# A change to a kernel

A Trainium2 kernel in Tile. Each change is traced through the code before it is run; then its result is given, and at the end why.

## The inputs

From the reference program:

~~~python
kernel_name = 'mk_metaformer_d4_conv_nhwc96_8481a1'
~~~

The reference program's inputs, by name, type and shape:

~~~text
x: float32 [4, 64, 64, 96]
L0_conv_ln_gamma: float32 [96]
L0_conv_ln_beta: float32 [96]
L0_conv_W_in: float32 [96, 4896]
L0_conv_b_in: float32 [4896]
L0_conv_W_out: float32 [96, 96]
L0_conv_b_out: float32 [96]
L0_ffn_W1: float32 [384, 96]
L0_ffn_b1: float32 [384]
L0_ffn_W2: float32 [96, 384]
L0_ffn_b2: float32 [96]
L1_conv_in_proj_w: float32 [384, 96]
L1_conv_conv_w: float32 [192, 1, 3, 3]
L1_conv_conv_b: float32 [192]
L1_conv_x_proj_weight: float32 [4, 38, 192]
L1_conv_dt_projs_weight: float32 [4, 192, 6]
L1_conv_dt_projs_bias: float32 [4, 192]
L1_conv_A_logs: float32 [768, 16]
L1_conv_Ds: float32 [768]
L1_conv_out_norm_w: float32 [192]
L1_conv_out_norm_b: float32 [192]
L1_conv_out_proj_w: float32 [96, 192]
L1_ffn_W1: float32 [384, 96]
L1_ffn_b1: float32 [384]
L1_ffn_W2: float32 [96, 384]
L1_ffn_b2: float32 [96]
L2_conv_in_proj_w: float32 [384, 96]
L2_conv_conv_w: float32 [192, 1, 3, 3]
L2_conv_conv_b: float32 [192]
L2_conv_x_proj_weight: float32 [4, 38, 192]
L2_conv_dt_projs_weight: float32 [4, 192, 6]
L2_conv_dt_projs_bias: float32 [4, 192]
L2_conv_A_logs: float32 [768, 16]
L2_conv_Ds: float32 [768]
L2_conv_out_norm_w: float32 [192]
L2_conv_out_norm_b: float32 [192]
L2_conv_out_proj_w: float32 [96, 192]
L2_ffn_W1: float32 [384, 96]
L2_ffn_b1: float32 [384]
L2_ffn_W2: float32 [96, 384]
L2_ffn_b2: float32 [96]
L3_conv_in_proj_w: float32 [384, 96]
L3_conv_conv_w: float32 [192, 1, 3, 3]
L3_conv_conv_b: float32 [192]
L3_conv_x_proj_w: float32 [4, 38, 192]
L3_conv_dt_w: float32 [4, 192, 6]
L3_conv_dt_b: float32 [4, 192]
L3_conv_A_logs: float32 [768, 16]
L3_conv_Ds: float32 [768]
L3_conv_ln_g: float32 [192]
L3_conv_ln_b: float32 [192]
L3_conv_out_proj_w: float32 [96, 192]
L3_ffn_W1: float32 [384, 96]
L3_ffn_b1: float32 [384]
L3_ffn_W2: float32 [96, 384]
L3_ffn_b2: float32 [96]
~~~

## The kernel

This version passes the check below. Parts that the changes do not touch are left out, as marked.

~~~python
from contextlib import ExitStack
import numpy as np
import concourse.bass as bass
import concourse.tile as tile
from concourse import mybir
from concourse._compat import with_exitstack
from concourse.masks import make_identity
F32 = mybir.dt.float32
F16 = mybir.dt.float16
BF16 = mybir.dt.bfloat16
F8 = mybir.dt.float8e5
AF = mybir.ActivationFunctionType
ALU = mybir.AluOpType
NB = 4
HW = 64
L = HW * HW
C = 96
NS = 16
DI = 192
R = 6
HID = 4 * C
T = 1024
MM = 512
G = MM // 128
NSTRIP = L // MM
SR = MM // HW
NSEG = L // T
PAD = HW + 2
CHUNKS = (((0, 0), (64, 1)), ((64, 0), (0, 1)), ((128, 0), (128, 1)))
NB3 = 96
NC2 = 2 * NS
XPW = NB3 + 2 * R
W_IN = 0
W_OUT = W_IN + 6 * 128
W_CW = W_OUT + 2 * C
W_CB = W_CW + 9 + 6
W_DTB = W_CB + 2
W_AL = W_DTB + 6
W_DS = W_AL + 6 * NS
W_LN = W_DS + 6
W_XP = W_LN + 4
W_SSM = W_XP + 6 * XPW
LG, LQ = C // 32, NS // 4
LT = LG * LQ
# ... lines 45 to 52 left out
F_N = F_B2 + C
FILL = 1536
ON_POOL = (4, 12)
def columns(lhs, rhs, place):
    n = int(np.prod(rhs.shape[1:])) * (4 if rhs.dtype == F32 else 1)
    if place is None:
        return n
    rows, cols = lhs.shape[0], int(np.prod(lhs.shape[1:]))
    return n / (max(1, 128 // max(rows, 32)) * max(1, 128 // max(cols, 32)))
class InOrder:
    def __init__(self, tc, engine):
        self.tc, self.engine, self.last = tc, engine, None
        self.columns = 0
    def __getattr__(self, name):
        f = getattr(self.engine, name)
        def call(*a, **k):
            ins = f(*a, **k).ins
            if name == "matmul":
                self.columns += columns(a[1], a[2], k.get("tile_position"))
            elif name == "transpose":
                self.columns += columns(a[1], a[2], None)
            if self.last is not None:
                self.tc.add_manual_dep(
                    ins,
                    self.last,
                    mybir.DependencyInfo(mybir.DependencyClass.NoSync, mybir.DependencyReason.DATA),
                    reason="in order",
                )
            self.last = ins.name
        return call
class Chain:
    def __init__(self, gen, need=False):
        self.gen, self.need, self.done = gen, need, False
@with_exitstack
def metaformer(ctx: ExitStack, tc: tile.TileContext, x, l0_ab, l0_rest, ssm, ffn, out):
    nc = tc.nc
    pe, act, dve, pool, sp = (
        InOrder(tc, e) for e in (nc.tensor, nc.scalar, nc.vector, nc.gpsimd, nc.sync)
    )
    pools = {
        n: ctx.enter_context(tc.tile_pool(name=f"sb{n}", bufs=n)) for n in (1, 2, 3, 4, 5, 6, 13)
    }
    dram = ctx.enter_context(tc.tile_pool(name="dram", bufs=6, space=bass.MemoryType.DRAM))
    pbc = ctx.enter_context(tc.tile_pool(name="pbc", bufs=2, space=bass.MemoryType.PSUM))
    def sb(bufs, tag, shape, dtype=F32):
        return pools[bufs].tile(shape, dtype, tag=tag, name=tag)
    def const(name, shape, dtype=F32):
        return pools[1].tile(shape, dtype, name=name)
    wides = []
    def wide():
        return wides[0].tile([128, T], F32, tag="bc", name="bc")
    banks = {"free": 2, "back": 0, "pool": pbc}
    def bank(name):
        banks["free"] -= 1
        return banks["pool"].tile([128, MM], F32, tag="ps", name=name)
    def release():
        banks["back"] += 1
    def settle():
        banks["free"] += banks["back"]
        banks["back"] = 0
    def pump(chain):
        if chain is None or chain.done:
            return False
        if callable(chain.need):
            if not chain.need():
                return False
        elif chain.need and banks["free"] < 1:
            return False
        try:
            chain.need = next(chain.gen)
        except StopIteration:
            chain.done = True
        return True
    def drain(chain, others=lambda: None, until=lambda: False):
        while chain is not None and not chain.done and not until():
            if not pump(chain):
                others()
            settle()
    ident = const("ident", [128, 128])
    make_identity(nc, ident)
    twice = const("twice", [128, 128])
    for k in range(2):
        p = slice(64 * k, 64 * k + 64)
        dve.tensor_copy(twice[p, 0:64], ident[p, p])
        dve.tensor_copy(twice[p, 64:128], ident[p, p])
    stacked = twice[:, 0:64]
    mod32 = sb(3, "h", [NB3, 32])
    dve.tensor_tensor(mod32, ident[0:NB3, 0:32], ident[0:NB3, 32:64], ALU.add)
    dve.tensor_tensor(mod32, mod32, ident[0:NB3, 64:96], ALU.add)
    sel = const("sel", [NB3, NS, 128], BF16)
    for n in range(NS):
        for k in range(2):
            at = NS * k + n
            dve.tensor_copy(
                sel[:, n, 64 * k : 64 * k + 64], mod32[:, at : at + 1].to_broadcast([NB3, 64])
            )
    nothing = const("nothing", [NB3, 128], BF16)
    pool.memset(nothing, 0.0)
    fold = const("fold", [128, 32])
    dve.tensor_tensor(fold, ident[:, 0:32], ident[:, 32:64], ALU.add)
    dve.tensor_tensor(fold, fold, ident[:, 64:96], ALU.add)
    dve.tensor_tensor(fold, fold, ident[:, 96:128], ALU.add)
    ones = const("ones", [128, 1])
    pool.memset(ones, 1.0)
    minus = const("minus", [128, 1])
    pool.memset(minus, -1.0)
    small = {}
    for i, e in enumerate((1e-5, 1e-6)):
        small[e] = const(f"small{i}", [128, 1])
        pool.memset(small[e], e)
    ffw = []
    for layer in range(4):
        raw = sb(3, "da", [128, F_N])
        sp.dma_start(out=raw, in_=ffn[layer])
        w1 = const(f"w1_{layer}", [C, HID], F8)
        dve.tensor_copy(w1, raw[0:C, 0:HID], saturate=False)
        w2 = const(f"w2_{layer}", [128, 3, C], F8)
        dve.tensor_copy(w2, raw[:, F_W2:F_B1].rearrange("p (h c) -> p h c", h=3), saturate=False)
        b8 = sb(3, "h", [128, 3 + C], F8)
        dve.tensor_copy(b8, raw[:, F_B1:F_N], saturate=False)
        b = const(f"b_{layer}", [128, 3 + C])
        dve.tensor_copy(b, b8)
        ffw.append((w1, w2, b))
    class Norm:
        def __init__(self):
            t = sb(13, "norm", [128, 3, G])
            self.v, self.r, self.nm = (t[:, i, :] for i in range(3))
            self.known = False
        def measure(self, src, width, e):
            st = sb(5, "st", [128, G, 6])
            mv = sb(5, "mv", [128, G, 2])
            for g in range(G):
                dve.bn_stats(st[:, g, :], src[:, g, 0:width])
                if g % 2:
                    yield
            for g in range(G):
                dve.bn_aggr(mv[:, g, :], st[:, g, :])
            yield
            act.activation(self.v, mv[:, :, 1], AF.Identity, bias=small[e])
            act.activation(self.nm, mv[:, :, 0], AF.Copy, scale=-1.0)
            pending.append(self)
        def settle(self):
            act.activation(self.r, self.r, AF.Exp, scale=-0.5)
            yield
            refine(self.r, self.v)
            pool.tensor_tensor(self.nm, self.nm, self.r, ALU.mult)
    pending = []
    def logarithms():
        for n in pending:
            act.activation(n.r, n.v, AF.Ln)
            n.known = True
        pending.clear()
    def refine(r, v):
        t = sb(5, "t", [128, G])
        pool.tensor_tensor(t, r, r, ALU.mult)
        pool.tensor_tensor(t, t, v, ALU.mult)
        pool.tensor_scalar(t, t, -0.5, 1.5, ALU.mult, ALU.add)
        pool.tensor_tensor(r, r, t, ALU.mult)
    def normalise(dst, src, width, r, nm):
        for g in range(G):
            act.activation(
                dst[:, g, 0:width],
                src[:, g, 0:width],
                AF.Identity,
                bias=nm[:, g : g + 1],
                scale=r[:, g : g + 1],
            )
    def transpose_strip(ps, src, lo, hi):
        for g in range(G):
            pe.transpose(ps[0 : hi - lo, 128 * g : 128 * g + 128], src[:, g, lo:hi], ident)
    def tokens(d, s):
        return d[s * MM : (s + 1) * MM, :].rearrange("(g p) c -> p g c", p=128)
    class Weights:
        def __init__(self, layer):
            self.layer, self.xp = layer, None
            self.w = sb(2, "w", [128, W_XP])
            sp.dma_start(out=self.w, in_=ssm[layer - 1, :, 0:W_XP])
        def derive(self):
            w = self.w
            self.decay = sb(2, "decay", [128, 6 * NS])
            act.activation(self.decay, w[:, W_AL:W_DS], AF.Exp)
            dve.tensor_scalar(self.decay, self.decay, -1.0, None, ALU.mult)
            skip = sb(2, "skip", [128, 3])
            dve.tensor_tensor(skip, w[:, W_DS : W_DS + 3], w[:, W_DS + 3 : W_DS + 6], ALU.add)
            self.skip = sb(2, "skipd", [128, 3, 64])
            for c in range(3):
                dve.tensor_scalar(self.skip[:, c, :], stacked, skip[:, c : c + 1], None, ALU.mult)
        def load_xp(self):
            if self.xp is None:
                self.xp = sb(1, "xp", [128, 6 * XPW])
                sp.dma_start(out=self.xp, in_=ssm[self.layer - 1, :, W_XP:W_SSM])
        def derive_taps(self, some):
            if 0 in some:
                self.lo = sb(1, "tap_lo", [128, 9, 128])
                self.hi = sb(1, "tap_hi", [128, 6, 128])
            for t in some:
                src, dst = (ident, self.lo[:, t, :]) if t < 9 else (twice, self.hi[:, t - 9, :])
                act.activation(dst, src, AF.Copy, scale=self.w[:, W_CW + t : W_CW + t + 1])
    weights = {}
    class Image:
        pass
    def join_orders(im, s, hold):
        yr, yc = hold["in"].pop(s)
        if s + 1 < NSTRIP:
            load_y(im, s + 1, hold)
        cols_a, part_c = hold["cols"]
        yt = sb(2, "yt", [128, G, DI])
        def join(ps, g):
            t0, r0 = 128 * g, SR * s + 2 * g
            o, hi = ps[:, g % 2, 0:128], ps[:, g % 2, 128:DI]
            pe.matmul(o, yr[:, t0 : t0 + 128], ident, start=True, stop=False)
            for r in range(2):
                v = cols_a.rearrange("p (c r) -> p r c", r=HW)[:, r0 + r, :]
                pe.matmul(o[64 * r : 64 * r + 64], v, ident, start=False, stop=True)
            yield
            pe.matmul(hi, yc[:, t0 : t0 + 128], ident[0:64, 0:64], start=True, stop=False)
            for r in range(2):
                for k in range(2):
                    p = slice(64 * k, 64 * k + 64)
                    v = part_c.rearrange("p (c r) -> p r c", r=HW)[p, r0 + r, :]
                    q = 64 * r + 32 * k
                    pe.matmul(
                        hi[q : q + 32], v, ident[p, p], start=False, stop=True, tile_position=(64 * k, q)
                    )
        for pair in range(2):
# ... lines 278 to 281 left out
            yield
            act.copy(yt[:, 2 * pair : 2 * pair + 2, :], ps)
            release()
            yield pair == 0
# ... lines 286 to 289 left out
    def mixer_out(im, layer, s, hold):
# ... lines 291 to 299 left out
        for i, (a, b, z) in enumerate(((0, 128, zl), (128, 192, zh))):
# ... lines 301 to 312 left out
            for v, z, m in ((g[0], zl, 128), (g[1], zh, 64)):
                pool.tensor_tensor(v[0:m], v[0:m], z[0:m], ALU.mult)
                yield
        yield True
        ps = bank("out_proj")
        for q in range(G):
            t = slice(128 * q, 128 * q + 128)
            o = ps[:, C * q : C * q + C]
            pe.matmul(o, g[0][:, t], w[:, W_OUT : W_OUT + C], start=True, stop=False)
            pe.matmul(o, g[1][0:64, t], w[0:64, W_OUT + C : W_OUT + 2 * C], start=False, stop=True)
            yield
        yield
        x1 = sb(2, "x1", [128, G, C])
        dve.tensor_tensor(x1, xr, ps[:, 0 : G * C].rearrange("p (g c) -> p g c", g=G), ALU.add)
        release()
        yield
# ... lines 329 to 331 left out
    def load_x(im, s):
        xr = sb(2, "xr", [128, G, C])
        sp.dma_start(out=xr, in_=tokens(im.x, s))
        return xr
    def load_y(im, s, hold):
        t = slice(s * MM, (s + 1) * MM)
        yr, yc = sb(3, "pad0", [128, MM]), sb(3, "pad1", [64, MM])
        sp.dma_start(out=yc, in_=im.y[2, 0:64, t])
        sp.dma_start(out=yr[0:64], in_=im.y[0, 0:64, t])
        sp.dma_start(out=yr[64:128], in_=im.y[1, 0:64, t])
        hold["in"][s] = yr, yc
    def load_z(im, s):
        t = slice(s * MM, (s + 1) * MM)
        zl, zh = sb(2, "zl", [128, MM]), sb(2, "zh", [64, MM])
        sp.dma_start(out=zl, in_=im.z[0:128, t])
        sp.dma_start(out=zh, in_=im.z[128:DI, t])
        return zl, zh, load_x(im, s)
    def measure_x(im, s, hold):
        x1 = load_x(im, s)
        yield
        yield
        norm = Norm()
        yield from norm.measure(x1, C, 1e-5)
        hold["x", s] = x1, norm
    def feed_forward(im, layer, s, hold, dst):
# ... lines 357 to 364 left out
        ps = bank("ff_xt")
# ... lines 366 to 369 left out
        xq = sb(1, "xq", [C, MM], F8)
        dve.tensor_copy(xq, ps[0:C], saturate=False)
        release()
        yield True
# ... lines 374 to 390 left out
        ps = bank("ff_y")
# ... lines 392 to 427 left out
        ps = bank("in_xt")
# ... lines 429 to 433 left out
    def project_in(im, layer, s, hold):
        w, xt = weights[layer].w, hold["xt"]
        pads = [sb(3, f"pad{i}", [128, SR + 2, PAD]) for i in range(2)]
        before = hold["pads"].get(s - 1)
# ... lines 438 to 447 left out
        for i, p in enumerate(pads):
# ... lines 449 to 452 left out
            v = ps.rearrange("p (h w) -> p h w", w=HW)
            m = 128 if i == 0 else 64
            act.copy(p[0:m, 1 : 1 + SR, inner], v[0:m])
            if i == 1:
                act.copy(p[64:128, 0:SR, inner], v[64:128])
            if before is not None:
                act.copy(before[i][0:m, SR + 1, inner], v[0:m, 0, :])
                act.copy(p[0:m, 0, inner], before[i][0:m, SR, inner])
            release()
        zs = []
        for i, m in ((0, 128), (1, 64)):
            yield True
            o = W_IN + 256 + 128 * i
            ps = bank("z")
            pe.matmul(ps[0:m], w[0:C, o : o + m], xt, start=True, stop=True)
            yield
            z = sb(2, "zl" if i == 0 else "zh", [m, MM])
            act.copy(z, ps[0:m])
            release()
            zs.append(z)
        hold["z"][s] = zs
    def take_in(im, layer, s, hold):
        yield from normalise_in(im, s, hold)
        yield
        yield from project_in(im, layer, s, hold)
    def gate_z(im, s, hold):
        if s < NSTRIP:
            for z in hold["z"][s]:
                act.activation(z, z, AF.Silu)
    def store_z(im, s, hold):
        if s < NSTRIP:
            t = slice(s * MM, (s + 1) * MM)
            for z, a in zip(hold["z"].pop(s), (0, 128)):
                sp.dma_start(out=im.z[a : a + z.shape[0], t], in_=z)
    def convolve(im, layer, s, hold):
# ... lines 488 to 496 left out
        for i, group in enumerate(groups):
            ps = bank("conv")
            for at, (lhs, rhs) in enumerate(group):
                pe.matmul(ps, lhs, rhs, start=at == 0, stop=at == len(group) - 1)
                yield
            v = sb(1, f"u{i}", [128, MM])
            act.copy(v, ps)
            release()
            yield i == 0
# ... lines 506 to 511 left out
        store_z(im, s + 1, hold)
        t = slice(s * MM, (s + 1) * MM)
        cols_a, part_c = hold["cols"]
        sp.dma_start(out=im.u[0, 0:64, t], in_=raw[0][0:64])
        sp.dma_start(out=im.u[1, 0:64, t], in_=raw[0][64:128])
        sp.dma_start(out=im.u[2, 0:64, t], in_=raw[1][0:64])
        for p, src, dst, c0, nc_ in (
            (slice(0, 128), raw[0], cols_a, 0, HW),
            (slice(0, 64), raw[1], part_c, 0, HW // 2),
            (slice(64, 128), raw[1], part_c, HW // 2, HW // 2),
        ):
            pool.tensor_copy(
# ... lines 524 to 537 left out
    def between(im, layer, dst=None):
        hold = {"in": {}, "pads": {}, "z": {}}
        new = dram.tile([L, C], F32, tag="x", name="x") if dst is None else dst
        def columns():
            return sb(1, "cols_a", [128, L]), sb(1, "part_c", [128, L // 2])
        def first():
            if layer:
                cols_a, part_c = hold["cols"] = columns()
                sp.dma_start(out=cols_a[0:64], in_=im.y[1, 64:128, :])
                sp.dma_start(out=cols_a[64:128], in_=im.y[0, 64:128, :])
# ... lines 548 to 552 left out
                load_y(im, 0, hold)
            for _ in range(9 if layer else 3):
                yield
        yield [Chain(first())]
        done = {"y": 0, "x": 0, "end": 0}
        def joins():
            for s in range(NSTRIP):
                yield lambda: done["x"] > s - 2
                yield True
                yield from join_orders(im, s, hold)
                done["y"] += 1
        def mixers():
            for s in range(NSTRIP):
                yield lambda: done["end"] > s - 2 and (
                    layer == 0 or (done["y"] > s and hold["y", s][1].known)
                )
                if layer:
                    yield from mixer_out(im, layer, s, hold)
                else:
                    yield from measure_x(im, s, hold)
                done["x"] += 1
        def feeds():
            for s in range(NSTRIP):
                yield lambda: done["x"] > s and hold["x", s][1].known
                yield from feed_forward(im, layer, s, hold, new)
                done["end"] += 1
        yield [Chain(f()) for f in (feeds, mixers, joins)[: 3 if layer else 2]]
        if dst is not None:
            return
        def second():
            if layer + 1 not in weights:
                weights[layer + 1] = Weights(layer + 1)
                for _ in range(4):
# ... lines 586 to 591 left out
            im.u = dram.tile([3, 128, L], F32, tag="u", name="u")
            im.z = dram.tile([DI, L], F32, tag="z", name="z")
            hold["cols"] = columns()
            hold["in"][0] = load_x(im, 0)
            yield
            yield
        yield [Chain(second())]
        done = {"in": 0, "out": 0}
        def takes():
            for s in range(NSTRIP):
                yield lambda: done["out"] > s - 3
                yield from take_in(im, layer + 1, s, hold)
                done["in"] += 1
        def convolves():
            yield lambda: done["in"] > 0
            gate_z(im, 0, hold)
            yield
            yield
            store_z(im, 0, hold)
            for s in range(NSTRIP):
                yield lambda: done["in"] > min(s + 1, NSTRIP - 1)
                yield True
                yield from convolve(im, layer + 1, s, hold)
                done["out"] += 1
        yield [Chain(f()) for f in (convolves, takes)]
    class Job:
        def __init__(self, rounds, rate=1.4, patience=17):
            self.rounds, self.rate, self.credit = rounds, rate, 0.0
            self.patience, self.waited = patience, 0
            self.chains, self.done = [], False
        def step(self):
            self.credit = min(self.credit + self.rate, 3.0)
            while self.credit >= 1 and not self.done:
                self.credit -= 1
                while not self.done and all(c.done for c in self.chains):
                    if pending:
                        break
                    self.chains = next(self.rounds, None)
                    self.done = self.chains is None
                if self.done:
                    break
                if any([pump(c) for c in self.chains]) or not pending:
                    self.waited = 0
                    continue
                self.waited += 1
                if self.waited >= self.patience:
                    logarithms()
                    self.waited = 0
        def finish(self, eager=False):
            while not self.done:
                self.step()
                if eager and pending:
                    logarithms()
                settle()
    class Item:
        def __init__(self, im, layer, d, seg, chunk):
            self.im, self.layer, self.d, self.seg, self.chunk = im, layer, d, seg, chunk
            self.first, self.last = (seg == 0, seg == NSEG - 1) if d == 0 else (seg == NSEG - 1, seg == 0)
    class Segment:
        pass
    def load_segment(item):
        sg = Segment()
        t = slice(item.seg * T, (item.seg + 1) * T)
        sg.steps = False
        sg.us = [sb(4, "u", [128, T]) for _ in range(3)]
        for c in range(3):
            sp.dma_start(out=sg.us[c], in_=item.im.u[c, :, t])
        weights[item.layer].load_xp()
        sg.bs = sb(2, "bs", [NB3, T], BF16)
        sg.cs = dram.tile([2 * NC2, T], F32, tag="cs", name="cs")
        return sg
    def prepare_segment(item, sg):
        xp = weights[item.layer].xp
        rows = sg.rows = sb(1, "rows", [128, T])
        for k in range(2):
            cols = slice(k * MM, (k + 1) * MM)
            ps = bank("x_proj")
            for c in range(3):
                o = (3 * item.d + c) * XPW
                pe.matmul(
                    ps[0:XPW], xp[:, o : o + XPW], sg.us[c][:, cols], start=c == 0, stop=c == 2
                )
                if c:
                    yield
            bs = sg.bs[:, cols]
            act.copy(rows[0:XPW, cols], ps[0:XPW])
            sg.steps = k == 1
            act.copy(bs[0:32], ps[0:32])
            yield
            rem = rows[64:96, cols]
            dve.tensor_tensor(rem, ps[0:32], bs[0:32], ALU.subtract)
            release()
            yield
            for p in (32, 64):
                act.copy(bs[p : p + 32], rem)
            yield k == 0
        sp.dma_start(out=sg.cs, in_=rows[0 : 2 * NC2])
        pool.tensor_tensor(sg.bs[64:96], rows[64:96], sg.bs[64:96], ALU.subtract)
    def prepare_chunk(item):
        w, sg = weights[item.layer].w, item.sg
        i = 3 * item.d + item.chunk
        bias = w[:, W_DTB + i : W_DTB + i + 1]
        f = w[NB3 : NB3 + 2 * R, W_IN + 128 * i : W_IN + 128 * (i + 1)]
        delta, du = sb(2, "delta", [128, T]), sb(2, "du", [128, T])
        for k in range(2):
            cols = slice(k * MM, (k + 1) * MM)
            ps = bank("dt_proj")
            pe.matmul(ps, f, sg.rows[NB3 : NB3 + 2 * R, cols], start=True, stop=True)
            yield
            act.activation(delta[:, cols], ps, AF.Identity, bias=bias)
            release()
            yield k == 0
        act.activation(delta, delta, AF.Softplus)
        logarithms()
        yield
        yield
        pool.tensor_tensor(du, delta, sg.us[item.chunk], ALU.mult)
        item.delta, item.du = delta, du
    def next_segment(items):
        sg = load_segment(items[0])
        for i in items:
            i.sg = sg
        yield
        yield
        yield True
        yield from prepare_segment(items[0], sg)
    def scans(stages, jobs, pac):
        items = [
            Item(im, layer, d, seg if d == 0 else NSEG - 1 - seg, chunk)
            for im, layer in stages
            for d in range(2)
            for seg in range(NSEG)
            for chunk in range(3)
        ]
        at = lambda q: items[q] if 0 <= q < len(items) else None
        sg = load_segment(items[0])
        for i in items[:3]:
            i.sg = sg
        drain(Chain(prepare_segment(items[0], sg), True))
        drain(Chain(prepare_chunk(items[0]), True))
        tiles = [(i, n) for i in items for n in range(NS)]
        last = len(tiles) - 1
        live = {}
        carries = {}
        per = 2 * NSEG * 3
        def start(i):
            if i.first:
                carries[i.chunk] = sb(2, f"carry{i.chunk}", [128, NS])
                pool.memset(carries[i.chunk], 0.0)
            i.carry = carries[i.chunk]
        def on_pool(k):
            return 0 <= k <= last and tiles[k][1] in ON_POOL
        def rows_of(i, first, dst):
            for half in range(2):
                row = first + NS * half
                sp.dma_start(
                    out=dst[64 * half : 64 * half + 64],
                    in_=i.sg.cs[row : row + 1, :].to_broadcast([64, T]),
                )
        def c_rows(k):
            i, n = tiles[k]
            c = live[k, "c"] = sb(6, "c", [128, T])
            rows_of(i, NC2 + n, c)
        def b_from_dram(k):
            i, n = tiles[k]
            b = live[k, "b"] = sb(1, "e", [128, T])
            rows_of(i, n, b)
        def times_b_on_pool(k):
            i, n = tiles[k]
            b = live[k, "b"]
            pool.tensor_tensor(b, i.du, b, ALU.mult)
        def decays(k):
            i, n = tiles[k]
            da = live[k, "da"] = wide() if on_pool(k) else sb(3, "da", [128, T])
            at = (3 * i.d + i.chunk) * NS + n
            act.activation(da, i.delta, AF.Exp, scale=weights[i.layer].decay[:, at : at + 1])
        def b_rows(k):
            i, n = tiles[k]
            b = live[k, "b"] = wide()
            for half in range(2):
                cols = slice(half * MM, (half + 1) * MM)
                pe.matmul(
                    b[:, cols], sel[:, n, :], i.sg.bs[:, cols], start=True, stop=True
                )
        def scan(k, beside):
            i, n = tiles[k]
            da, b = live.pop((k, "da")), live.pop((k, "b"))
            if not on_pool(k):
                dve.tensor_tensor(b, i.du, b, ALU.mult)
            beside()
            h = live[k, "h"] = sb(3, "h", [128, T])
            step = slice(None, None, -1 if i.d else 1)
            dve.tensor_tensor_scan(
                h[:, step],
                da[:, step],
                b[:, step],
                initial=i.carry[:, n : n + 1],
                op0=ALU.mult,
                op1=ALU.add,
            )
        def carry(k):
            i, n = tiles[k]
            if not i.last:
                end = 0 if i.d else T - 1
                act.copy(i.carry[:, n : n + 1], live[k, "h"][:, end : end + 1])
        def times_c(k):
            i, n = tiles[k]
            c = live[k, "c"]
            pool.tensor_tensor(c, live.pop((k, "h")), c, ALU.mult)
        def add_quarters(i, v, lhs, start, stop):
            for k in range(2):
                for j in range(2):
                    p = slice(64 * j, 64 * j + 64)
                    o = 64 * (j ^ k)
                    pe.matmul(
                        i.acc[o : o + 64, j * MM : (j + 1) * MM],
                        lhs[p],
                        v[p, k * MM : (k + 1) * MM],
                        start=start,
                        stop=stop,
                        tile_position=(64 * j, o),
                    )
        def accumulate(k):
            i, n = tiles[k]
            h = live.pop((k, "c"))
            if n == 0:
                i.acc = pac.tile([128, T], F32, tag="acc", name="acc")
                if i.d == 0:
                    add_quarters(i, i.sg.us[i.chunk], weights[i.layer].skip[:, i.chunk, :], True, False)
                else:
                    add_quarters(i, i.yf, stacked, True, False)
            add_quarters(i, h, stacked, False, n == NS - 1)
        def keep_busy(i, n):
            for j in range(n):
                pe.matmul(
                    i.acc[:, j % 2 * MM : (j % 2 + 1) * MM],
                    nothing,
                    sel[:, 0 : MM // 128, :],
                    start=False,
                    stop=False,
                )
        def take(i):
            i.y = sb(2, "y", [128, T])
            act.copy(i.y, i.acc)
        def store(i):
            for j in range(2):
                for k in range(2):
                    o = 64 * (j ^ k)
                    t = i.seg * T + k * MM
                    sp.dma_start(
                        out=i.im.y[i.chunk, 64 * j : 64 * j + 64, t : t + MM],
                        in_=i.y[o : o + 64, j * MM : (j + 1) * MM],
                    )
        chain = segment = None
        start(items[0])
        c_rows(0)
        c_rows(1)
        decays(0)
        decays(1)
        b_rows(0)
        b_from_dram(ON_POOL[0])
        working = []
        def work():
            while working and working[0].done:
                working.pop(0)
            if working:
                working[0].step()
        for k in range(last + 5):
            q, n = divmod(k, NS)
            if k <= last:
                item = items[q]
                nxt = at(q + 1)
                if n == 0:
                    if q % per == 0:
                        item.im.y = dram.tile([3, 128, L], F32, tag="y", name="y")
                        working += jobs[q // per]
                    if item.chunk == 2:
                        drain(segment, work, lambda: nxt.sg.steps)
                    chain = Chain(prepare_chunk(nxt), True) if nxt is not None else None
                if item.chunk == 1 and n == 4 and at(q + 2) is not None:
                    if q % per == per - 2:
                        for job in jobs[q // per][:1]:
                            while not job.done:
                                work()
                                settle()
                    segment = Chain(next_segment(items[q + 2 : q + 5]))
                if n == 8 and nxt is not None:
                    start(nxt)
                if n == 8 and nxt is not None and nxt.d == 1:
                    nxt.yf = sb(2, "y", [128, T])
                    sp.dma_start(out=nxt.yf, in_=nxt.im.y[nxt.chunk, :, nxt.seg * T : (nxt.seg + 1) * T])
            def beside():
                pump(chain)
                pump(segment)
                if n == 13:
                    drain(chain, work)
                    if item.chunk == 2:
                        drain(segment, work)
                work()
            full = items[(k - 4) // NS] if k >= 4 and (k - 4) % NS == NS - 1 else None
            if full is not None:
                take(full)
            if 0 <= k - 1 <= last:
                carry(k - 1)
            if k + 2 <= last:
                c_rows(k + 2)
                if not on_pool(k + 2):
                    decays(k + 2)
            if on_pool(k + 5):
                b_from_dram(k + 5)
            if n == 11:
                logarithms()
            if on_pool(k + 1):
                decays(k + 1)
            elif k + 1 <= last:
                b_rows(k + 1)
            if 0 <= k - 1 <= last:
                times_c(k - 1)
            if on_pool(k + 2):
                times_b_on_pool(k + 2)
            before = pe.columns - (2 * MM if on_pool(k + 1) else 0)
            if k <= last:
                scan(k, beside)
            if full is not None:
                store(full)
            if 0 <= k - 3 <= last:
                fill = max(0, FILL - int(pe.columns - before)) // MM
                if tiles[k - 3][1] == NS - 1:
                    keep_busy(tiles[k - 3][0], fill)
                accumulate(k - 3)
                if tiles[k - 3][1] < NS - 1:
                    keep_busy(tiles[k - 3][0], fill)
            settle()
        while working:
            work()
            settle()
    def gated(images, job, pac):
        blocks = [sb(4, "u", [128, T]) for _ in range(4)] + [sb(2, "w", [128, T])]
        for i, v in enumerate(blocks):
            n = min(T, 3 * LT * 128 - i * T)
            sp.dma_start(out=v[0:C, 0:n], in_=l0_ab[:, i * T : i * T + n])
        rest = sb(1, "e", [128, T])
        sp.dma_start(out=rest[0:C, 0:L0_BIAS], in_=l0_rest[0:C, 0:L0_BIAS])
        bias = const("l0_bias", [128, L0_N - L0_BIAS])
        sp.dma_start(out=bias, in_=l0_rest[:, L0_BIAS:L0_N])
        def block(kind, i):
            b = kind * LT + i
            return blocks[b // 8][0:C, b % 8 * 128 : b % 8 * 128 + 128]
        def col(i):
            return bias[:, i : i + 1]
        b_out = bias[:, L0_BO - L0_BIAS : L0_N - L0_BIAS]
        class Strip:
            pass
        def load(im, s):
            st = Strip()
            st.im, st.s = im, s
            st.xr = sb(2, "x1", [128, G, C])
            sp.dma_start(out=st.xr, in_=tokens(im.src, s))
            return st
        def prepare(st):
            norm, again = Norm(), Norm()
# ... lines 953 to 959 left out
            pool.tensor_scalar(var, norm.v, -1e-6, None, ALU.add)
            pool.tensor_tensor(var, var, norm.r, ALU.mult)
            pool.tensor_tensor(var, var, norm.r, ALU.mult)
            pool.tensor_scalar(var, var, 1e-3, None, ALU.add)
            pending.append(again)
# ... lines 965 to 969 left out
            refine(again.r, again.v)
            pool.tensor_tensor(norm.r, norm.r, again.r, ALU.mult)
            pool.tensor_tensor(norm.nm, norm.nm, again.r, ALU.mult)
            yield
            xh = sb(2, "bs", [128, G, C])
            normalise(xh, st.xr, C, norm.r, norm.nm)
            yield True
# ... lines 977 to 979 left out
            at = 3 * LT + 2
            rows = sb(1, ("rows", "xp")[st.s % 2], [C, 2, MM])
            st.xn, st.gate = rows[:, 0, :], rows[:, 1, :]
            act.activation(
                st.xn, ps[0:C], AF.Identity, bias=col(at + 2)[0:C], scale=col(at + 1)[0:C]
# ... lines 985 to 987 left out
            ps = bank("l0_gate")
            pe.matmul(ps[0:C], rest[0:C, L0_GATE : L0_GATE + C], st.xn, start=True, stop=True)
            yield
            act.activation(st.gate, ps[0:C], AF.Sigmoid, bias=col(at)[0:C])
# ... lines 992 to 996 left out
            for kind in range(2):
                yield True
                ps = bank("l0_dv")
                o = kind * C
                pe.matmul(ps[0:C], rest[0:C, o : o + C], st.xn, start=True, stop=True)
                yield
                b = col(3 * LT + kind)[0:C]
                if kind == 0:
                    act.activation(one[0:C, 0:MM], ps[0:C], AF.Identity, bias=b)
                else:
                    dve.scalar_tensor_tensor(
                        one[0:C, MM:T], ps[0:C], b, one[0:C, 0:MM], ALU.add, ALU.mult
                    )
                release()
            yield
            for dst, cols in ((st.delta, slice(0, MM)), (st.du, slice(MM, T))):
                for g in range(LG):
                    for q in range(4):
                        sp.dma_start(
                            out=dst[g][32 * q : 32 * q + 32], in_=one[32 * g : 32 * g + 32, cols]
                        )
        def finish(st):
            y = sb(6, "c", [C, MM])
            dve.tensor_tensor(y, st.gate, acc[0:C], ALU.mult)
            xr = sb(2, "yt", [128, G, C])
            sp.dma_start(out=xr, in_=tokens(st.im.src, st.s))
# ... lines 1023 to 1027 left out
            for g in range(G):
                pe.matmul(
                    ps[:, C * g : C * g + C],
                    y[:, 128 * g : 128 * g + 128],
# ... lines 1032 to 1035 left out
            yield
            dve.tensor_tensor(
                xr, xr, ps[:, 0 : G * C].rearrange("p (g c) -> p g c", g=G), ALU.add
            )
# ... lines 1040 to 1042 left out
        acc = pac.tile([128, MM], F32, tag="sum", name="sum")
        strips = [(im, s) for im in images for s in range(NSTRIP)]
        st = load(*strips[0])
        drain(Chain(prepare(st)))
        ahead = ending = None
        def project(t):
            st, i = t["st"], t["i"]
            t["ab"] = wide()
            for kind in range(2):
                pe.matmul(
                    t["ab"][:, kind * MM : (kind + 1) * MM], block(kind, i), st.xn, start=True, stop=True
                )
        def recur(t):
            st, i, ab = t["st"], t["i"], t["ab"]
            g = i // LQ
            da = sb(3, "da", [128, T])[:, 0:MM]
            dve.scalar_tensor_tensor(da, ab[:, 0:MM], col(i), st.delta[g], ALU.add, ALU.mult)
            db = ab[:, MM:T]
            dve.scalar_tensor_tensor(db, db, col(LT + i), st.du[g], ALU.add, ALU.mult)
            h = t["h"] = sb(3, "h", [128, T])[:, 0:MM]
            dve.tensor_tensor_scan(
                h, da, db, initial=st.carry[:, i : i + 1], op0=ALU.mult, op1=ALU.add
            )
        def project_c(t):
            t["c"] = pac.tile([128, MM], F32, tag="c", name="c")
            pe.matmul(t["c"], block(2, t["i"]), t["st"].xn, start=True, stop=True)
        def times_c(t):
            st, i, h = t["st"], t["i"], t["h"]
            act.copy(st.carry[:, i : i + 1], h[:, MM - 1 : MM])
            c = sb(6, "c", [128, T])[:, 0:MM]
            act.activation(c, t["c"], AF.Identity, bias=col(2 * LT + i))
            pool.tensor_tensor(c, h, c, ALU.mult)
            t["h"] = c
        def accumulate(three):
            for t in three:
                g, q = divmod(t["i"], LQ)
                pe.matmul(
                    acc[32 * g : 32 * g + 32],
                    fold,
                    t["h"],
                    start=q == 0,
                    stop=q == LQ - 1,
                    tile_position=(0, 32 * g),
                )
        order = [LQ * g + q for q in range(LQ) for g in range(LG)]
        tiles = [(im, s, i) for im, s in strips for i in order]
        made = {}
        current, coming, carry = None, st, None
        def make(k):
            nonlocal current, coming, ahead, carry
            if k >= len(tiles):
                return
            im, s, i = tiles[k]
            if i == 0:
                drain(ahead, help_job)
                current = coming
                if s == 0:
                    carry = sb(2, "l0_carry", [128, LT])
                    pool.memset(carry, 0.0)
                    im.x = dram.tile([L, C], F32, tag="x", name="x")
                current.carry = carry
                ahead = None
                if k // LT + 1 < len(strips):
                    coming = load(*strips[k // LT + 1])
                    ahead = Chain(prepare(coming))
            made[k] = {"st": current, "i": i}
            project(made[k])
        def help_job():
            if job is not None and not job.done:
                job.step()
        make(0)
        for k in range(len(tiles) + 2):
# ... lines 1115 to 1117 left out
            if 0 <= k - 1 < len(tiles):
                project_c(made[k - 1])
                times_c(made[k - 1])
            if k > LG and (k - 2) % LG == LG - 1:
                three = [made.pop(j) for j in range(k - 1 - LG, k - 1)]
                accumulate(three)
                if three[-1]["i"] == LT - 1:
                    drain(ending, help_job)
                    ending = Chain(finish(three[-1]["st"]))
            for c in (ending, ahead, ahead, ahead):
                if c is not None:
                    pump(c)
            if k >= NSTRIP * LT and job is not None:
                job.step()
            settle()
# ... lines 1133 to 1139 left out
    with tc.tile_pool(name="pbig", bufs=2, space=bass.MemoryType.PSUM) as wides_pool:
        wides.append(wides_pool)
        with tc.tile_pool(name="pl0", bufs=1, space=bass.MemoryType.PSUM) as pl0:
# ... lines 1143 to 1145 left out
        for at in range(len(stages)):
# ... lines 1147 to 1152 left out
        with tc.tile_pool(name="pac", bufs=1, space=bass.MemoryType.PSUM) as pac:
            scans(stages, jobs, pac)
    with tc.tile_pool(name="pend", bufs=6, space=bass.MemoryType.PSUM) as pend:
        banks.update(free=6, back=0, pool=pend)
# ... lines 1157 to 1159 left out
    def tiles(v):
        v = v.reshape(*v.shape[:-2], LG, 32, LQ, 4)
        n = v.ndim
        v = v.transpose(*range(n - 4), n - 4, n - 2, n - 1, n - 3)
        return v.reshape(*v.shape[:-4], LT, 128)
# ... lines 1165 to 1176 left out
def _chunks(v):
    v = v.reshape(2, 2, DI, -1)
    v = [np.concatenate([v[:, o, c : c + 64] for c, o in halves], 1) for halves in CHUNKS]
    return np.stack(v, 1).transpose(2, 0, 1, 3)
# ... lines 1181 to 1185 left out
        for chunk, halves in enumerate(CHUNKS):
# ... lines 1187 to 1197 left out
        for chunk, halves in enumerate(CHUNKS):
# ... lines 1199 to 1215 left out
def _ffn(W1, b1, W2, b2):
    w = np.zeros((128, F_N), np.float32)
    w[:C, :HID] = W1.T
    w[:, F_W2:F_B1] = W2.T.reshape(3, 128, C).transpose(1, 0, 2).reshape(128, -1)
    w[:, F_B1:F_B2] = b1.reshape(3, 128).T
    w[:, F_B2:F_N] = b2
    return w
# ... lines 1223 to 1230 left out
def kernel(**inputs):
# ... lines 1232 to 1247 left out
    args = [nc.dram_tensor(n, a.shape, mybir.dt.from_np(a.dtype), kind="ExternalInput").ap() for n, a in arrays.items()]
    args.append(nc.dram_tensor("out_0", (NB * L, C), F32, kind="ExternalOutput").ap())
# ... lines 1250 to 1254 left out
~~~

## The check

Each version is built for the chip and then run in the instruction-level simulator with its race detector on. The run must end, and the outputs must be finite and agree with the reference within bounds. A version can fail by a data race, a semaphore race, a deadlock, NaN or inf, wrong values, a read of memory that it has not written, or a refusal by the build. The simulator fills memory that was never written with NaN and refuses most reads of bytes that still belong to an earlier tile. Tile gives a tile its slot at its first write; tiles of one tag take their slots in the order in which the code first writes them, while other ready work may be reordered; a deadlock over slots is found when the kernel is built. The race detector takes semaphore waits and drains, with what follows from them, as order. Queue order serves between TensorE's matmuls and transposes, except in the row-tile case below; on another engine it does not order a compute instruction's write after an earlier compute instruction's read, whatever the distance. It also counts as data races, when nothing orders them, two engines on one PSUM bank and 32-partition quadrant, reads included; two matmuls from different row tiles of one tiling mode into one bank and quadrant; and two Pool instructions in which different Q7 cores both read or both write the same 16 partitions, the cores being counted from each operand's start partition. A wait on an engine's compute instruction covers its earlier compute instructions. Most reads of SBUF or PSUM bytes last written under another tensor's name are refused, padding included.

## Change 1, to the kernel above

~~~diff
--- before.py
+++ after.py
@@ -146,6 +146,9 @@
             dve.tensor_copy(
                 sel[:, n, 64 * k : 64 * k + 64], mod32[:, at : at + 1].to_broadcast([NB3, 64])
             )
+    less = const("less", [64, 32], BF16)
+    for p in (0, 32):
+        dve.tensor_scalar(less[p : p + 32], ident[p : p + 32, p : p + 32], -1.0, None, ALU.mult)
     nothing = const("nothing", [NB3, 128], BF16)
     pool.memset(nothing, 0.0)
     fold = const("fold", [128, 32])
@@ -678,15 +681,20 @@
             sg.steps = k == 1
             act.copy(bs[0:32], ps[0:32])
             yield
-            rem = rows[64:96, cols]
-            dve.tensor_tensor(rem, ps[0:32], bs[0:32], ALU.subtract)
+            for parts in (1, 2):
+                pe.matmul(ps[0:32], ident[0:32, 0:32], rows[0:32, cols], start=True, stop=False)
+                for i in range(parts):
+                    p = slice(32 * i, 32 * i + 32)
+                    pe.matmul(
+                        ps[0:32], less[p], bs[p], start=False, stop=i == parts - 1, tile_position=(32 * i, 0)
+                    )
+                yield
+                act.copy(bs[32 * parts : 32 * parts + 32], ps[0:32])
+                if parts == 1:
+                    yield
             release()
-            yield
-            for p in (32, 64):
-                act.copy(bs[p : p + 32], rem)
             yield k == 0
         sp.dma_start(out=sg.cs, in_=rows[0 : 2 * NC2])
-        pool.tensor_tensor(sg.bs[64:96], rows[64:96], sg.bs[64:96], ALU.subtract)
     def prepare_chunk(item):
         w, sg = weights[item.layer].w, item.sg
         i = 3 * item.d + item.chunk
@@ -739,6 +747,8 @@
                 carries[i.chunk] = sb(2, f"carry{i.chunk}", [128, NS])
                 pool.memset(carries[i.chunk], 0.0)
             i.carry = carries[i.chunk]
+        def ready(i):
+            return lambda: i.sg.steps and banks["free"] > 0
         def on_pool(k):
             return 0 <= k <= last and tiles[k][1] in ON_POOL
         def rows_of(i, first, dst):
@@ -865,9 +875,7 @@
                     if q % per == 0:
                         item.im.y = dram.tile([3, 128, L], F32, tag="y", name="y")
                         working += jobs[q // per]
-                    if item.chunk == 2:
-                        drain(segment, work, lambda: nxt.sg.steps)
-                    chain = Chain(prepare_chunk(nxt), True) if nxt is not None else None
+                    chain = Chain(prepare_chunk(nxt), ready(nxt)) if nxt is not None else None
                 if item.chunk == 1 and n == 4 and at(q + 2) is not None:
                     if q % per == per - 2:
                         for job in jobs[q // per][:1]:
@@ -884,15 +892,17 @@
                 pump(chain)
                 pump(segment)
                 if n == 13:
-                    drain(chain, work)
                     if item.chunk == 2:
                         drain(segment, work)
+                    drain(chain, work)
                 work()
             full = items[(k - 4) // NS] if k >= 4 and (k - 4) % NS == NS - 1 else None
             if full is not None:
                 take(full)
             if 0 <= k - 1 <= last:
                 carry(k - 1)
+            if on_pool(k + 1):
+                decays(k + 1)
             if k + 2 <= last:
                 c_rows(k + 2)
                 if not on_pool(k + 2):
@@ -901,9 +911,7 @@
                 b_from_dram(k + 5)
             if n == 11:
                 logarithms()
-            if on_pool(k + 1):
-                decays(k + 1)
-            elif k + 1 <= last:
+            if k + 1 <= last and not on_pool(k + 1):
                 b_rows(k + 1)
             if 0 <= k - 1 <= last:
                 times_c(k - 1)
~~~

### Trace

1. The diff, hunk by hunk.
- Hunk 1: new constant `less` [64, 32] BF16, pool sb1, written by VectorE from `ident[0:32, 0:32]` and `ident[32:64, 32:64]` times -1.
- Hunk 2: in `prepare_segment`, the VectorE subtract into `rows[64:96]`, two ScalarE copies and the final Pool subtract are replaced by matmuls into `ps[0:32]` (pool pbc, tag "ps") and ScalarE copies into `bs[32:64]` and `bs[64:96]`.
- Hunk 3: new `ready(i)`, reading `i.sg.steps` and `banks["free"]`.
- Hunk 4: the `drain(segment, ...)` at n == 0 goes; the chunk chain gets `ready(nxt)` as its first need.
- Hunk 5: at n == 13 the segment is drained before the chain; `decays(k + 1)` for a Pool tile moves ahead of `c_rows(k + 2)`.
- Hunk 6: `b_rows(k + 1)` keeps its place under the same condition, rewritten.

2. `less`. Is every byte written before its first read? p = 0 writes partitions 0-31 and p = 32 writes 32-63, all 32 columns, so both halves hold -I. The input and output of each instruction start on the same partition. -1 and 0 are exact in BF16. The tile takes 64 bytes a partition. The writes precede all readers in code, and Tile adds the wait.

3. Arithmetic of hunk 2, for k = 0, cols 0:512. `act.copy(rows[0:XPW, cols], ps[0:XPW])` puts B in fp32 into `rows[0:32]`, with XPW = 96 + 12 = 108. `act.copy(bs[0:32], ps[0:32])` gives hi = bf16(B).
- parts = 1: the identity matmul with `start=True` writes B, then `less[0:32]` against `bs[0:32]` adds -hi. The copy gives `bs[32:64]` = bf16(B - hi) = mid.
- parts = 2: B again, then -hi, then `less[32:64]` against `bs[32:64]` adds -mid. The copy gives `bs[64:96]` = bf16(B - hi - mid).
The old code produced rem = B - hi, mid = bf16(rem) and bf16(rem - mid). If each matmul lands alone, the three parts match.

4. Written-bits and legality. `start=True` clears the bits of the bank in quadrant 0 only, then sets columns 0-511 by writing them. The later `start=False` matmuls accumulate. Operand pairs are fp32 with fp32, and bf16 with bf16. The output is fp32 in PSUM with 512 columns, which is one bank. For i = 1, `less[32:64]` and `bs[32:64]` both start at partition 32 and the output starts at 0, so `tile_position=(32, 0)` agrees with the start partitions. Nothing here is illegal as an operand.

5. Cross-engine order on `ps`. The identity matmul reads `rows[0:32]`, written by ScalarE, and overwrites `ps[0:32]`, read by both ScalarE copies. These are dependencies between two engines within one tile, and Tile turns them into semaphore waits. The parts = 2 identity matmul likewise waits for `act.copy(bs[32:64], ps[0:32])`. That wait follows from a ScalarE wait on the last parts = 1 matmul, so it orders the whole first group before the second.

6. Row tiles inside one group. Do two matmuls of different row tiles write one bank and quadrant with no wait between them?
- parts = 1: the identity matmul has K = 32 at partition 0, M = 32. The i = 0 matmul has tile (0, 0), K = 32, M = 32. Both use row tile 0, so queue order serves.
- parts = 2: identity at row 0, i = 0 at `tile_position=(0, 0)`, i = 1 at `tile_position=(32, 0)`. The last two have the same shape (`less[p]` is [32, 32]), so they share one tiling mode. Both write `ps[0:32]`: same bank, quadrant 0, same 512 columns.
What could order i = 1 after i = 0? `InOrder` adds only a `NoSync` edge, which fixes queue position and emits no wait. Tile gives two TensorE instructions on one bank queue order only. The i = 1 matmul reads `bs[32:64]`, written by ScalarE. That write depends on the parts = 1 matmuls, not on the parts = 2, i = 0 matmul, so any wait it brings does not cover the pair. No `yield`, drain or other instruction lies between the two in the `for i in range(parts)` loop. The Trainium skill, "PSUM — Partial Sum Buffer", states that different row tiles may not access one bank at once, that software must synchronise them, and that such writes into one bank and quadrant raised the collision error when measured. The check counts this pair as a data race. It is traced first in `drain(Chain(prepare_segment(items[0], sg), True))` at k = 0, and again at k = 1 and in every later segment.

7. Compare `add_quarters`: its row tiles j = 0 and j = 1 write columns `j * MM`, which are different banks of `acc`. The `hi` matmuls of `join_orders` write different quadrants q. The new pair has neither separation.

8. Removed writes to `rows[64:96]`. `sp.dma_start(out=sg.cs, in_=rows[0 : 2 * NC2])` reads partitions 0-63, and `prepare_chunk` reads 96-107. Both ranges come from the `rows[0:XPW]` copy. All 96 partitions of `bs` are written for both halves before `b_rows` reads them. No unwritten read appears.

9. Bank count. Each k still takes one bank and calls `release()` once. The bank is held over 6 yields where it was 3 before the release. At k = 0, `yield k == 0` asks for a free bank before the k = 1 allocation. With two slots and the counter `banks["free"]` guarding each `bank(...)`, the allocation discipline is unchanged.

10. Hunks 3-5, tracing. The segment chain is created at chunk 1, n = 4. `load_segment` sets `i.sg` on the first pump, long before chunk 2, n = 0, so `ready(nxt)` finds `sg`. `sg.steps` turns true right after the k = 1 copy into `rows`, so `prepare_chunk` reads both halves after they are written. For chunks 0 and 1, `nxt.sg.steps` is already true. At chunk 1, n = 13, `drain(chain, work)` could spin only if both banks stay held. The segment holds at most one, and `work` advances the job that holds the other, which then releases it. At chunk 2 the segment drains first, then the chain.

11. `rows` has one slot. The new segment's first write must follow the last reader of the old one, which is `prepare_chunk` of chunk 2, made at chunk 1, n = 0. Both chains are pumped once per step. The old chain's last `rows` matmul comes at about its third pump. The segment's `rows` write comes at about its sixth pump after n = 4. Bank stalls could shift this, but that interplay was present before the change.

12. Hunk 5-6, `wide()` order. Each step still takes exactly one "bc" tile: `decays(k + 1)` or `b_rows(k + 1)`. The moved activation now precedes `decays(k + 2)` on ScalarE and follows `carry(k - 1)`. The slot it needs was freed by `scan(k - 1)`, issued in the previous step. `i.delta` for n + 1 = 4 or 12 belongs to the current item. No cycle forms.

13. Weighing. Operands are legal, the values match in exact sequence, and the schedule changes close. One fault is certain on every schedule: the (0, 0) and (32, 0) matmuls of parts = 2 write the same bank and quadrant with only queue order between them. A slot deadlock from the longer bank hold is possible but not shown by the printed lines. The forecast is a data race in the first `prepare_segment`.

Verdict before the run: it fails with a data race (chance of passing: 6 in 100).

### Result

The version failed with a data race.

~~~text
PsumBankConflict: PSUM bank conflict (core 0): PE WRITE(x_proj_10613) and the earlier PE WRITE(x_proj_10613) both use PSUM bank 1, partitions 0-31, and nothing orders them: the earlier instruction is PE instruction #2353 and engine PE is only synchronized with PE instructions through #2350. PSUM collision: two Tensor Engine matmuls from different row tiles (stationary operands at SBUF partitions 0 and 32, tiling mode 32x32) write the same PSUM bank quadrant (partitions 0-31 and 0-31) without ordering. The PE array runs different row tiles of one tiling mode concurrently; on trn2 this is NRT error 1004 (PSUM_COLLISION) at 4 or more fp32 columns per matmul and silently wrong sums at 1-2 columns.
Prior Instruction I-10623 :  PE Matmult out=[dt.float32@x_proj_10613_set:[[512, 32], [1, 512]]] in=[dt.bfloat16@bs_10610_set:[[1024, 32], [1, 512]], dt.bfloat16@less_127_set:[[32, 32], [1, 32]]] start_tensor_calc=False stop_tensor_calc=False tile_size=(32, 32) tile_position=(0, 0) ldweights=False 
Current Instruction I-10624 :  PE Matmult out=[dt.float32@x_proj_10613_set:[[512, 32], [1, 512]]] in=[dt.bfloat16@bs_10610_set+32768:[[1024, 32], [1, 512]], dt.bfloat16@less_127_set+1024:[[32, 32], [1, 32]]] start_tensor_calc=False stop_tensor_calc=True tile_size=(32, 32) tile_position=(32, 0) ldweights=False  update:S[PE_49]+=3
~~~

## Trying a fix

Step 6 of the trace found this. #2353 is the `i = 1` matmul at `tile_position=(32, 0)`; it and the `i = 0` matmul at (0, 0) write `ps[0:32]`. PE's wait reaches only #2350. A repair must give each sum into that quadrant one row tile, as one 64-row contraction does.

~~~diff
--- before.py
+++ after.py
@@ -684,9 +684,8 @@
             for parts in (1, 2):
                 pe.matmul(ps[0:32], ident[0:32, 0:32], rows[0:32, cols], start=True, stop=False)
-                for i in range(parts):
-                    p = slice(32 * i, 32 * i + 32)
-                    pe.matmul(
-                        ps[0:32], less[p], bs[p], start=False, stop=i == parts - 1, tile_position=(32 * i, 0)
-                    )
+                p = slice(0, 32 * parts)
+                pe.matmul(
+                    ps[0:32], less[p], bs[p], start=False, stop=True, tile_position=(0, 0)
+                )
                 yield
                 act.copy(bs[32 * parts : 32 * parts + 32], ps[0:32])
~~~

Both halves of `less` hold -I, so one matmul over `bs[0:64]` subtracts hi and mid together. Every write to `ps[0:32]` now starts at row 0, where queue order serves. A 64 by 32 stationary operand with a tile position already appears in `join_orders`. What remains is the changed schedule: banks held longer, and chunk chains now waiting on `steps`, which could hide a slot deadlock. The pump counts make that unlikely. Chance of passing: 83 in 100.

The patched version passed the check.

The run confirms that one contraction over `bs[0:64]` removes the collision and that the longer bank hold and reordered drains pass together; no run tested those hunks alone, nor was the patched version run on a chip. The patch cures the fault and gives up no part of the change. The printed code shows no second place to mend. The try's "#2353 is the `i = 1` matmul" is false: #2353 is the earlier matmul, `i = 0` at (0, 0). Its "A repair must give each sum into that quadrant one row tile" is too strict: a wait between the two matmuls would order them as well.

## Why change 1 failed

The rule, in the message and in the Trainium skill, "PSUM — Partial Sum Buffer": different row tiles of one tiling mode must not write one bank and quadrant unsynchronised. With 512 columns a chip would be harmed too, by the collision error. Before the change these lines were safe because VectorE, ScalarE and Pool formed the residuals, and every matmul into `ps` had its stationary operand at partition 0.

The trace in hindsight. Step 6 decided it. Step 9's "6 yields where it was 3" holds: between `bank("x_proj")` and `release()` the old code has 2 + 1 = 3 (two under `if c`, one after the `bs[0:32]` copy), and the new code has 2 + 1 + 2 + 1 = 6. Step 10 has one false detail: `load_segment` does not set `i.sg`; `next_segment` does, in `i.sg = sg`, on the same first pump, so its conclusion stands. Steps 10 and 11 rested on left-out job code and estimated pump counts. The patched version keeps the longer bank hold and the reordered drains, so the slot deadlock doubted in step 13 did not occur there.

To carry over. When a change splits a contraction into matmuls whose operands start at different partitions, check whether two of one tile size write the same PSUM bank and quadrant. Queue order does not order them; they need a wait or an explicit drain between them, separate banks or quadrants, or a single row tile, as with one matmul over the joined partitions.
